# A change to a kernel

A Trainium2 kernel in raw Bass. Each change is traced through the code before it is run; then its result is given, and at the end why.

## The inputs

From the reference program:

~~~python
kernel_name = 'mk_prb_d1_jaxref_r4_1e84d6'
_drawn_inputs = setup_inputs
def setup_inputs(seed: int=0):
    np.random.seed(seed)
    _w = jnp.asarray
    def _L0_attn_setup():
        import jax, jax.numpy as jnp
        import numpy as np
        N_HEADS = 16
        HEAD_DIM = 64
        ROPE_THETA = 10000.0
        EPS = 1e-06
        def _rmsnorm(x, w):
            rms = jnp.sqrt(jnp.mean(jnp.square(x), axis=-1, keepdims=True) + EPS)
            return x / rms * w
        def _rope(x, cos, sin):
            x1, x2 = jnp.split(x, 2, axis=-1)
            return jnp.concatenate([x1 * cos - x2 * sin, x1 * sin + x2 * cos], axis=-1)
        key = jax.random.key(seed)
        ks = jax.random.split(key, 3)
        B, T, C = (2, 512, 256)
        x = jax.random.normal(ks[0], (B, T, C), dtype=jnp.float32)
        wqkv = jax.random.normal(ks[1], (3 * N_HEADS * HEAD_DIM, C), dtype=jnp.float32) * C ** (-0.5)
        wo = jax.random.normal(ks[2], (C, N_HEADS * HEAD_DIM), dtype=jnp.float32) * (N_HEADS * HEAD_DIM) ** (-0.5)
        q_norm_w = jnp.ones((HEAD_DIM,), dtype=jnp.float32)
        k_norm_w = jnp.ones((HEAD_DIM,), dtype=jnp.float32)
        return {'x': x, 'wqkv': wqkv, 'wo': wo, 'q_norm_w': q_norm_w, 'k_norm_w': k_norm_w}
    _L0_attn_in = _L0_attn_setup()
    def _L0_ffn_setup():
        import jax, jax.numpy as jnp
        import numpy as np
        B, S, H, E = (2, 2048, 256, 8)
        SCALE = 0.5
        key = jax.random.key(seed)
        k1, k2 = jax.random.split(key)
        x = jax.random.normal(k1, (B, S, H), dtype=jnp.float32)
        gate_w = jax.random.normal(k2, (E, H), dtype=jnp.float32) * 0.02
        coeff = SCALE * (1.0 + 0.05 * jnp.arange(E, dtype=jnp.float32))
        expert_w = coeff[:, None, None] * jnp.eye(H, dtype=jnp.float32)
        return {'x': x, 'gate_w': gate_w, 'expert_w': expert_w}
    _L0_ffn_in = _L0_ffn_setup()
    _d = {'L0_attn_x': _L0_attn_in['x'], 'L0_attn_wqkv': _L0_attn_in['wqkv'], 'L0_attn_wo': _L0_attn_in['wo'], 'L0_attn_q_norm_w': _L0_attn_in['q_norm_w'], 'L0_attn_k_norm_w': _L0_attn_in['k_norm_w'], 'L0_ffn_gate_w': _L0_ffn_in['gate_w'], 'L0_ffn_expert_w': _L0_ffn_in['expert_w']}
    _x0 = _d['L0_attn_x']
    _d['L0_attn_x'] = jax.random.normal(jax.random.fold_in(jax.random.key(seed), 1), (16, 512, 256), dtype=_x0.dtype)
    del _x0
    return _d
def setup_inputs(seed=0):
    import zlib
    import numpy as np
    out = dict(_drawn_inputs(seed))
    spreads = {'L0_attn_q_norm_w': (1.0, 0.6), 'L0_attn_k_norm_w': (1.0, 0.6)}
    factors = {}
    for name, (base, spread) in spreads.items():
        noise = np.random.default_rng([zlib.crc32(name.encode()), seed]).standard_normal(out[name].shape)
        drawn = base * np.exp(spread * noise) if base else spread * noise
        out[name] = jnp.asarray(drawn.astype(out[name].dtype))
    for name, factor in factors.items():
        out[name] = (out[name] * factor).astype(out[name].dtype)
    return out
~~~

## The kernel

This version passes the check below. Parts that the changes do not touch are left out, as marked.

~~~python
from contextlib import ExitStack
from functools import lru_cache
import numpy as np
import concourse.bass as bass
from concourse import mybir
from concourse.alu_op_type import AluOpType as ALU
ACT = mybir.ActivationFunctionType
AX = mybir.AxisListType
F32 = mybir.dt.float32
F32R = mybir.dt.float32r
BF16 = mybir.dt.bfloat16
U32 = mybir.dt.uint32
I32 = mybir.dt.int32
P = 128
HEADS = 16
D = 64
HEADS_OF_PAIR = 2
PAIRS = HEADS // HEADS_OF_PAIR
SCALE = D ** -0.5
RMS_EPS = 1e-6
LN_EPS = 1e-5
MASKED = -1e30
TERMS = ((0, 0), (0, 1), (1, 0))
ITEMS = (1, 3, 2, 0)
BANKS = 4
GROUP = 2
DEPTH = 3
LAST = (1, 1, 1, 2, 2, 2, 3, 3, 3, 4, 4, 4, 5, 5, 5)
STATS_PAIR = 4
NORM_PAIR = 5
XT_PAIR = 6
START_PAIR = 1
CHOOSE_PAIR = 7
class Seen:
    def __init__(self, eng):
        self.eng, self.n = eng, {}
    def __call__(self, sem, by=1):
        self.n[sem] = self.n.get(sem, 0) + by
        return self.n[sem]
def block_program(nc, x, wqkv_t, wo_t, norm_w, rope_cos, rope_sin, expert_t, out):
    B, T, C = x.shape
    NT = T // P
    NC = C // P
    E = expert_t.shape[2]
    PW = 2 * D
    U = B * PAIRS
    G = B // GROUP
    GT = GROUP * NT
    NS = GT + E - 1
    assert PW == P and E == PAIRS and C == 2 * P and T == 512 and B % GROUP == 0 and GROUP == 2
    x_rows = x.rearrange("b (t p) c -> b p t c", p=P)
    out_rows = out.rearrange("b (t p) c -> b p t c", p=P)
    with ExitStack() as ctx:
        def sb(name, shape, dt=F32):
            return ctx.enter_context(nc.sbuf_tensor(name, shape, dt))
        def sem(name):
            return ctx.enter_context(nc.semaphore(name))
        w_qkv = sb("w_qkv", [P, 2, NC, E + PAIRS * 3 * PW], F32R)
        w_out = sb("w_out", [P, 2, PAIRS, C], F32R)
        t_cos = sb("t_cos", [P, NT, 2, D])
        t_sin = sb("t_sin", [P, NT, 2, D])
        nw = sb("nw", [P, 2, D])
        ident = sb("ident", [P, P])
        ident_b = sb("ident_b", [P, P], BF16)
        mask_b = sb("mask_b", [P, P], BF16)
        counts_i = sb("counts_i", [P, NS], I32)
        tile_no = sb("tile_no", [P, NS])
        thresholds = sb("thresholds", [P, GT])
        tri_b = sb("tri_b", [P, P], BF16)
        ones_b = sb("ones_b", [P, P], BF16)
        before = sb("before", [P, E, E])
        neg_half = sb("neg_half", [P, 2, 4])
        xin = sb("xin", [P, NT, C])
        xn = sb("xn", [P, GROUP, NT, C])
        acc = sb("acc", [P, 4, NT, C])
        xn_t = sb("xn_t", [P, 2, NC, T], F32R)
        ln_stat = sb("ln_stat", [P, NT, 6])
        ln_mv = sb("ln_mv", [P, NT, 2])
        ln_ve = sb("ln_ve", [P, NT])
        ln_rstd = sb("ln_rstd", [P, NT])
        top = sb("top", [P, NT, 8])
        top_i = sb("top_i", [P, NT, 8], U32)
        chosen = sb("chosen", [P, NT])
        onehot = sb("onehot", [P, GT, E])
        onehot_b = sb("onehot_b", [P, (GT + 1) * E], BF16)
        rank = sb("rank", [P, GT + 1, E])
        filled = sb("filled", [P, E, GT])
        tiles_of_e = sb("tiles_of_e", [P, E])
        earlier = sb("earlier", [P, E, E])
        first_tile = sb("first_tile", [P, E])
        end_tile = sb("end_tile", [P, E])
        passed = sb("passed", [P, NS, E])
        tile_expert = sb("tile_expert", [P, NS])
        tile_expert_i = sb("tile_expert_i", [P, 2, NS], I32)
        slot_of_e = sb("slot_of_e", [P, GT, E])
        slot = sb("slot", [P, GT])
        slot_i = sb("slot_i", [P, 2, GT], U32)
        w_tile = sb("w_tile", [P, DEPTH, 2, NC, C], F32R)
        x_rows_s = sb("x_rows_s", [P, DEPTH, C])
        x_cols_s = sb("x_cols_s", [P, DEPTH, 2, NC, P], F32R)
        y_rows_s = sb("y_rows_s", [P, 2, C])
        y_back = sb("y_back", [P, NT, C])
        scores_g = sb("scores_g", [P, NT, E])
        qk_cos = sb("qk_cos", [P, 2, 2 * PW])
        qk_sin = sb("qk_sin", [P, 2, 2 * PW])
        qk_rot = sb("qk_rot", [P, NT, 2 * PW])
        qk_sq = sb("qk_sq", [P, 2, 4, D + 1])
        ss = sb("ss", [P, NT, 4])
        rms_inv = sb("rms_inv", [P, NT, 4])
        v = sb("v", [P, 3, NT, PW])
        q_t = sb("q_t", [P, 2, T], F32R)
        k_t = sb("k_t", [P, 2, T], F32R)
        prob = sb("prob", [P, 2, sum(range(1, NT + 1)) * P])
        prob_t = sb("prob_t", [P, 2, NT, T])
        neg_max = sb("neg_max", [P, NT, 2])
        row_sum = sb("row_sum", [P, 2, NT, 2])
        sum_inv = sb("sum_inv", [P, NT, 2])
        o_t = sb("o_t", [P, 2, 4, T], F32R)
        w_dram = nc.dram_tensor("w_dram", [E, P, 2, NC, C], F32).ap()
        x_dram = [nc.dram_tensor(f"x_dram{n}", [NS * P, C], F32).ap() for n in range(2)]
        y_dram = [nc.dram_tensor(f"y_dram{n}", [NS * P, C], F32).ap() for n in range(2)]
        ps_s = [ctx.enter_context(nc.psum_tensor(f"ps_s{i}", [P, 2, 512], F32)) for i in range(2)]
        ps_g = [ctx.enter_context(nc.psum_tensor(f"ps_g{i}", [P, 512], F32)) for i in range(BANKS)]
        s_consts_pool = sem("s_consts_pool")
        s_tables = sem("s_tables")
        s_x_first = sem("s_x_first")
        s_w_hi = sem("s_w_hi")
        s_iota_dve = sem("s_iota_dve")
        s_pool_self = sem("s_pool_self")
        s_dve_self = sem("s_dve_self")
        s_masks_pe = sem("s_masks_pe")
        w_loaded = [sem(f"w_loaded{i}") for i in range(6)]
        s_w_free = sem("s_w_free")
        s_x_loaded = sem("s_x_loaded")
        s_x_free = sem("s_x_free")
        s_var_pool = sem("s_var_pool")
        s_rstd_dve = sem("s_rstd_dve")
        s_xn_pe = sem("s_xn_pe")
        s_xt = sem("s_xt")
        s_xt_hi = sem("s_xt_hi")
        s_xt_lo = sem("s_xt_lo")
        s_gate = sem("s_gate")
        s_qkv = sem("s_qkv")
        s_sums = sem("s_sums")
        s_v = sem("s_v")
        s_products = sem("s_products")
        s_rot = sem("s_rot")
        s_scaled = sem("s_scaled")
        s_qk_t = sem("s_qk_t")
        s_qk_hi = sem("s_qk_hi")
        s_qk_lo = sem("s_qk_lo")
        s_scores = sem("s_scores")
        s_max = sem("s_max")
        s_prob = sem("s_prob")
        s_pt = sem("s_pt")
        s_prob_t = sem("s_prob_t")
# ... lines 157 to 192 left out
        def live(u):
            return 0 <= u < U
        def pair_of(u):
            return u % PAIRS
        def batch_of(u):
            return u // PAIRS
        def gate_cols(u):
            return E if pair_of(u) == 0 else 0
        def tile(t):
            return slice(t * P, (t + 1) * P)
        def width(k):
            return (ITEMS[k] + 1) * P
        def turns_x(u):
            return pair_of(u) == XT_PAIR and 0 <= batch_of(u) and batch_of(u) + 1 < B
        def ranks_in(u):
            return batch_of(u) // GROUP if live(u) and u % (GROUP * PAIRS) == PAIRS - 1 else None
        def slots_in(u):
            return ranks_in(u - 1)
        @lru_cache(None)
        def sorted_tiles(u):
            found = []
            for g in range(G):
                for s in range(NS):
                    if u == (U - 6 + LAST[s] if g == G - 1 else min(U - 6, g * GROUP * PAIRS + 13 + s)):
                        found.append(g * NS + s)
            return tuple(found)
        def back_in(u):
            for b in range(B):
                g, half = divmod(b, GROUP)
                if u == (U + half if g == G - 1 else g * GROUP * PAIRS + 28 + 3 * half):
                    return b
            return None
        def added_in(u):
            for b in range(B):
                g, half = divmod(b, GROUP)
                if u == (U + 1 + half if g == G - 1 else min(U, g * GROUP * PAIRS + 30 + 3 * half)):
                    return b
            return None
        def projection(u):
            if not 3 <= u < U + 3:
                return None
            return divmod(u - 3, 2)
        def prob_at(k):
            return sum(width(n) for n in range(k))
        def narrow(k):
            return ITEMS[k] <= 1
        def pt_parts(k):
            return ((0, 2),) if narrow(k) else ((0, 1), (1, 2))
        def pt_count(u, k, part):
            return sum(len(pt_parts(n)) for n in range(NT)) * u + sum(len(pt_parts(n)) for n in range(k)) + part + 1
# ... lines 243 to 273 left out
        def uses_until(u):
            return NC if u < -1 else uses_until(u - 1) + len(uses(u - 1))
        def g_bank(u, use):
            return (uses_until(u) + uses(u).index(use)) % BANKS
        def qkv_bank(u, t):
            return g_bank(u - 1 if t >= 3 else u - 2, f"qkv{t}")
        def qk_bank(u, n):
            return g_bank(u - 1, ("kt", "qt")[n])
        def xt_bank(b, c):
            return g_bank((b - 1) * PAIRS + XT_PAIR, f"xt{c}") if b else c
        def row_parts(b):
            return (slice(0, 2), slice(2, NT)) if b == B - 1 else (slice(0, NT),)
        def scatters(u):
            for n in range(3):
                g = slots_in(u - 1 - n)
                if g is not None and g < G - 1:
                    return g, range(3 * n, min(3 * n + 3, GT))
            for n in range(2):
                g = slots_in(u - n)
                if g == G - 1:
                    return g, range(NT * n, NT * n + NT)
            return None
        def gathers(u):
            found = []
            for n in range(2):
                b = back_in(u - n)
                if b is not None and b < B - GROUP:
                    found.append((b, range(2 * n, 2 * n + 2)))
                elif b is not None and n == 0:
                    found.append((b, range(NT)))
            return found
        def gathered(b):
            return xn[:, b % GROUP, :, :] if b >= B - GROUP else y_back[:, :, :]
        def back_sem(b):
            return (s_y_last[b % GROUP], 16 * NT) if b >= B - GROUP else (s_y_back[b % 2], NT * loads(b))
        def loads(i, of=2):
            return 16 * (i // of + 1)
        staged = (prob_t[:, :, :, :].rearrange("p a t n -> p (a t n)"), prob[:, :, :].rearrange("p h n -> p (h n)"),
                  acc[:, 0:2, :, :].rearrange("p a t c -> p (a t c)"))
        def weight_chunks():
            stop = (0, E + 3 * PW, E + PAIRS * 3 * PW // 2, E + PAIRS * 3 * PW)
            places = ((0, 0), (0, stop[1]), (0, 2 * stop[1]), (0, stop[1] + stop[2]), (1, 0), (2, 0))
            for n, (to, at) in enumerate(places):
                c, first, last = n % NC, stop[n // NC], stop[n // NC + 1]
                yield w_qkv[:, :, c, first:last], wqkv_t[:, c, first:last], staged[to][:, at:at + last - first]
        wo_raw = acc[:, 2:4, :, :].rearrange("p a t (n c) -> p (a t n) c", c=C)
        we_raw = y_back[:, :, :].rearrange("p (n k) c -> p n k c", n=2)
        @block.sync
        def _(sp):
            sp.dma_start(xin[:, :, :], x_rows[0]).then_inc(s_x_first, 16)
            for n, (dst, src, raw) in enumerate(weight_chunks()):
                if n == 2:
                    for dst, table in ((nw[:, :, :], norm_w), (t_cos[:, :, 0, :], rope_cos), (t_sin[:, :, 0, :], rope_sin)):
                        sp.dma_start(dst, table).then_inc(s_consts_pool, 16)
                sp.dma_start(raw, src).then_inc(w_loaded[n], 16)
            sp.dma_start(wo_raw, wo_t).then_inc(s_wo_loaded, 16)
            sp.wait_ge(s_x_zero, 1)
            for n in range(2):
                sp.dma_start(x_dram[n].rearrange("(s p) c -> p s c", p=P),
                             xn[:, 1, 0:1, :].to_broadcast([P, NS, C])).then_inc(s_zeroed, 16)
            for e in range(2):
                sp.dma_start(we_raw[:, e, :, :], expert_t[:, :, e, :]).then_inc(s_we_loaded[e], 16)
            def fetch(i):
                g, s = divmod(i, NS)
                if i >= DEPTH:
                    sp.wait_ge(s_xs_t, i - DEPTH + 1)
                    sp.wait_ge(s_expert, i - DEPTH + 1)
                sp.wait_ge(s_scattered, 16 * GT * (g + 1))
                sp.dma_start(x_rows_s[:, i % DEPTH, :], x_dram[g % 2][s * P:(s + 1) * P, :])\
                    .then_inc(s_xs_loaded[i % DEPTH], 16)
                sp.wait_ge(s_tiles, g + 1)
                for n in range(2):
                    sp.wait_ge(s_we_stored[n], 16 * E // 2)
                e = sp.value_load(tile_expert_i[0:1, g % 2, s:s + 1], min_val=0, max_val=E - 1)
                sp.dma_start(w_tile[:, i % DEPTH, :, :, :].rearrange("p a c n -> p (a c n)").bitcast(F32),
                             w_dram[bass.ds(e, 1), :, :, :, :].rearrange("e p a c n -> p (e a c n)"))\
                    .then_inc(s_w_tile[i % DEPTH], 16)
            def store(i):
                g, s = divmod(i, NS)
                sp.wait_ge(s_ys, i + 1)
                sp.dma_start(y_dram[g % 2][s * P:(s + 1) * P, :], y_rows_s[:, i % 2, :]).then_inc(s_y_stored[i % 2], 16)
            def unit(u):
                if 0 <= u < E:
                    sp.wait_ge(s_we_split, u + 1)
                    sp.dma_start(w_dram[u], w_tile[:, u % 2, :, :, :].bitcast(F32)).then_inc(s_we_stored[u % 2], 16)
                    if u + 2 < E:
                        sp.dma_start(we_raw[:, u % 2, :, :], expert_t[:, :, u + 2, :]).then_inc(s_we_loaded[u % 2], 16)
                b = batch_of(u)
                if live(u) and pair_of(u) == START_PAIR and b + 1 < B:
                    sp.wait_ge(s_x_free, b + 1)
                    sp.dma_start(xin[:, :, :], x_rows[b + 1]).then_inc(s_x_loaded, 16)
                if u == E + 2:
                    for i in range(DEPTH):
                        fetch(i)
                for i in sorted_tiles(u):
                    store(i)
                    if i + DEPTH < G * NS:
                        fetch(i + DEPTH)
                b = added_in(u)
                if b is not None:
                    for n, rows in enumerate(row_parts(b)):
                        sp.wait_ge(s_y_added, b + 1 + n)
                        sp.dma_start(out_rows[b][:, rows, :], acc[:, b % 4, rows, :]).then_inc(s_out_stored[b % 2], 16)
            for u in units:
                unit(u)
            for n in range(2):
                sp.wait_ge(s_out_stored[n], 16 * (B // 2 + n))
        @block.gpsimd
        def _(pool):
            seen = Seen(pool)
            pool.memset(ident[:, :], 0.0)
            pool.memset(ident_b[:, :], 0.0)
            pool.memset(mask_b[:, :], 0.0)
            pool.memset(tri_b[:, :], 0.0)
            pool.memset(ones_b[:, :], 1.0)
            pool.memset(before[:, :, :], 0.0)
            pool.memset(onehot_b[:, GT * E:], 0.0)
            pool.memset(xn[:, 1, 0, :], 0.0).then_inc(s_x_zero, 1)
            pool.memset(neg_half[:, :, :], -0.5)
            pool.memset(qk_sq[:, :, :, D:D + 1], D * RMS_EPS)
            pool.iota(counts_i[:, :], [[1, NS]], base=0, channel_multiplier=0).then_inc(s_pool_self, 1)
            pool.wait_ge(s_pool_self, seen(s_pool_self))
            for m in (ident, ident_b):
                pool.affine_select(out=m[:, :], in_=m[:, :], compare_op=ALU.not_equal, fill=1.0,
                                   base=0, pattern=[[-1, P]], channel_multiplier=1)
            pool.affine_select(out=mask_b[:, :], in_=mask_b[:, :], compare_op=ALU.is_ge, fill=MASKED,
                               base=0, pattern=[[-1, P]], channel_multiplier=1)
            pool.affine_select(out=tri_b[:, :], in_=tri_b[:, :], compare_op=ALU.is_ge, fill=1.0,
                               base=0, pattern=[[-1, P]], channel_multiplier=1).then_inc(s_masks_pe, 1)
            pool.affine_select(out=before[:, :, :], in_=before[:, :, :], compare_op=ALU.is_ge, fill=1.0,
                               base=0, pattern=[[-1, E], [1, E]], channel_multiplier=0)
            pool.tensor_copy(tile_no[:, :], counts_i[:, :]).then_inc(s_iota_dve, 1)
            def row_deviations(b):
                pool.wait_ge(s_var_pool, b + 1)
                pool.tensor_tensor(ln_rstd[:, :], ln_ve[:, :], neg_half[:, 0, :], ALU.pow).then_inc(s_rstd_dve, 1)
            def rotate(u, t):
                cos, sin, rot = [y.rearrange("p (h two d) -> p h two d", two=2, d=D // 2)
                                 for y in (qk_cos[:, t % 2, :], qk_sin[:, t % 2, :], qk_rot[:, t, :])]
                pool.wait_ge(s_products, NT * u + t + 1)
                for a in range(2):
                    r = pool.tensor_tensor(rot[:, :, a, :], cos[:, :, a, :], sin[:, :, 1 - a, :], ALU.add)
                r.then_inc(s_rot, 1)
            def scale(u, ts):
                pool.wait_ge(s_sums, NT * u + ts[-1] + 1)
                pool.tensor_tensor(rms_inv[:, ts[0]:ts[-1] + 1, :], ss[:, ts[0]:ts[-1] + 1, :], neg_half[:, :, :],
                                   ALU.pow).then_inc(s_pool_self, 1)
                pool.wait_ge(s_pool_self, seen(s_pool_self))
                for t in ts:
                    rot = qk_rot[:, t, :].rearrange("p (n d) -> p n d", d=D)
                    r = pool.tensor_tensor(rot, rot, rms_inv[:, t, :].unsqueeze(2).to_broadcast([P, 4, D]), ALU.mult)
                return r
            def scatter_rows(g, ts):
                pool.wait_ge(s_slots, g + 1)
                if g == 0 and ts.start == 0:
                    pool.wait_ge(s_zeroed, 32)
                for t in ts:
                    pool.indirect_dma_start(x_dram[g % 2], bass.IndirectOffsetOnAxis(ap=slot_i[:, g % 2, t:t + 1], axis=0),
                                            xn[:, t // NT, t % NT, :], None).then_inc(s_scattered, 16)
            def gather_rows(b, ts):
                g, half = divmod(b, GROUP)
                for n in range(2):
                    pool.wait_ge(s_y_stored[n], 16 * ((NS * (g + 1) + 1 - n) // 2))
                if 1 <= b < B - GROUP:
                    pool.wait_ge(s_y_added, b)
                for t in ts:
                    at = slot_i[:, g % 2, half * NT + t:half * NT + t + 1]
                    pool.indirect_dma_start(gathered(b)[:, t, :], None, y_dram[g % 2],
                                            bass.IndirectOffsetOnAxis(ap=at, axis=0)).then_inc(back_sem(b)[0], 16)
            def unit(u):
                if live(u + 1):
                    if u >= 0:
                        pool.wait_ge(s_qk_t, 2 * (u + 1))
                    rotate(u + 1, 0)
                    rotate(u + 1, 1)
                    scale(u + 1, (0, 1))
                    rotate(u + 1, 2)
                    rotate(u + 1, 3)
                    scale(u + 1, (2, 3)).then_inc(s_scaled, 1)
                if live(u) and pair_of(u) == STATS_PAIR and batch_of(u) + 1 < B:
                    row_deviations(batch_of(u) + 1)
                if scatters(u):
                    scatter_rows(*scatters(u))
                for b, ts in gathers(u):
                    gather_rows(b, ts)
            row_deviations(0)
            pool.wait_ge(s_consts_pool, 48)
            pool.tensor_scalar(nw[:, 0, :], nw[:, 0, :], SCALE * D, None, ALU.mult)
            for table in (t_cos, t_sin):
                r = pool.tensor_copy(table[:, :, 1, :], table[:, :, 0, :])
            r.then_inc(s_pool_self, 1)
            pool.wait_ge(s_pool_self, seen(s_pool_self))
            for table in (t_cos, t_sin):
                for t in range(NT):
                    r = pool.tensor_tensor(table[:, t, :, :], table[:, t, :, :], nw[:, :, :], ALU.mult)
            r.then_inc(s_tables, 1)
            for u in units:
                unit(u)
        @block.scalar
        def _(act):
            def take_xt(b):
                for c in range(NC):
                    act.wait_ge(s_xt, NC * b + c + 1)
                    act.activation(xn_t[:, 0, c, :], ps_g[xt_bank(b, c)][:, :], ACT.Copy).then_inc(s_xt_hi, 1)
            def take_qkv(u, t):
                gate = gate_cols(u)
                ps = ps_g[qkv_bank(u, t)][:, gate:]
                n = NT * u + t
                act.wait_ge(s_qkv, n + 1)
                if n >= 2:
                    act.wait_ge(s_sums, n - 1)
                act.activation(qk_sq[:, t % 2, :, 0:D], ps[:, 0:2 * PW].rearrange("p (n d) -> p n d", d=D), ACT.Square)
                if gate:
                    act.activation(scores_g[:, t, :], ps_g[qkv_bank(u, t)][:, 0:E], ACT.Copy).then_inc(s_gate, 1)
                act.activation(v[:, u % 3, t, :], ps[:, 2 * PW:3 * PW], ACT.Copy).then_inc(s_v, 1)
            def take_qk(u):
                for n, dst in enumerate((k_t, q_t)):
                    act.wait_ge(s_qk_t, 2 * u + n + 1)
                    act.activation(dst[:, 0, :], ps_g[qk_bank(u, n)][:, :], ACT.Copy).then_inc(s_qk_hi, 1)
            def softmax(u, k):
                i, w, n = ITEMS[k], width(k), NT * u + k
                act.wait_ge(s_max, n + 1)
                if n == 0:
                    act.wait_ge(s_w_free, 6)
                for h in range(HEADS_OF_PAIR):
                    r = act.activation(prob[:, h, prob_at(k):prob_at(k) + w], ps_s[n % 2][:, h, 0:w], ACT.Exp, bias=neg_max[:, i, h:h + 1],
                                       scale=1.0, accum_out=row_sum[:, u % 2, k, h:h + 1])
                    r.then_inc(s_prob, 1)
            def take_pt(u, k):
                i, w = ITEMS[k], width(k)
                if u == 0 and k == 0:
                    act.wait_ge(s_w_free, 4)
                for part, (h0, h1) in enumerate(pt_parts(k)):
                    act.wait_ge(s_pt, pt_count(u, k, part))
                    act.activation(prob_t[:, h0:h1, 0:i + 1, tile(i)],
                                   ps_g[g_bank(u + k // 2, f"pt{k}.{part}")][:, 0:(h1 - h0) * w].rearrange("p (h j q) -> p h j q",
                                                                                                 h=h1 - h0, q=P),
                                   ACT.Copy).then_inc(s_prob_t, 1)
            def scale_probs(u, k):
                n, w = NT * u + k, width(k)
                act.wait_ge(s_inv, 2 * u + k // 2 + 1)
                for h in range(HEADS_OF_PAIR):
                    r = act.activation(prob[:, h, prob_at(k):prob_at(k) + w], prob[:, h, prob_at(k):prob_at(k) + w], ACT.Copy, scale=sum_inv[:, k, h:h + 1])
                r.then_inc(s_narrow, 1)
            def split_weights(n):
                act.wait_ge(s_wo_loaded, 16)
                act.activation(w_out[:, 0, n, :], wo_raw[:, n, :], ACT.Copy)
                act.wait_ge(s_we_loaded[n % 2], loads(n))
                if n >= 2:
                    act.wait_ge(s_we_stored[n % 2], loads(n - 2))
                act.activation(w_tile[:, n % 2, 0, :, :], we_raw[:, n % 2, :, :], ACT.Copy).then_inc(s_split_hi, 1)
            def take_o(u):
                act.wait_ge(s_o, u + 1)
                act.activation(o_t[:, 0, u % 4, :], ps_g[g_bank(u + 1, "o")][:, :], ACT.Copy).then_inc(s_o_hi, 1)
            def take_xs(u, i):
                act.wait_ge(s_xs_t, i + 1)
                act.activation(x_cols_s[:, i % DEPTH, 0, :, :].rearrange("p c t -> p (c t)"), ps_g[g_bank(u, f"xs{i}")][:, 0:C],
                               ACT.Copy).then_inc(s_xs_hi, 1)
            def take_ys(u, i):
                act.wait_ge(s_expert, i + 1)
                if i >= 2:
                    act.wait_ge(s_y_stored[i % 2], loads(i - 2))
                act.activation(y_rows_s[:, i % 2, :], ps_g[g_bank(u, f"ex{i}")][:, 0:C], ACT.Copy).then_inc(s_ys, 1)
# ... lines 536 to 573 left out
                    take_qkv(u + 2, 1)
                if live(u):
                    softmax(u, 3)
                if live(u + 2):
                    take_qkv(u + 2, 2)
                if live(u):
                    scale_probs(u, 3)
                    take_pt(u, 1)
            def high_weights(n):
                dst, src, raw = tuple(weight_chunks())[n]
                act.wait_ge(w_loaded[n], 16)
                act.activation(dst[:, 0, :], raw, ACT.Copy).then_inc(s_w_hi, 1)
            high_weights(0)
            high_weights(1)
            take_xt(0)
            for u in units:
                unit(u)
        @block.tensor
        def _(pe):
            until = [() for _ in range(BANKS)]
            def bank(i, *released):
                for sem, n in until[i]:
                    pe.wait_ge(sem, n)
                until[i] = released
                return ps_g[i]
            def product(ps, lhs, rhs, parts):
                for c in parts:
                    for a, b in TERMS:
                        r = pe.matmul(ps, lhs(a, c), rhs(b, c), start=(c == parts[0] and (a, b) == TERMS[0]),
                                      stop=(c == parts[-1] and (a, b) == TERMS[-1]))
                return r
            def transpose_xn(b):
                pe.wait_ge(s_xn_pe, b + 1)
                for c in range(NC):
                    ps = bank(xt_bank(b, c), (s_xt_lo, NC * b + c + 1))
                    for t in range(NT):
                        r = pe.transpose(ps[:, tile(t)], xn[:, b % GROUP, t, tile(c)], ident[:, :])
                    r.then_inc(s_xt, 1)
            def qkv(u, t):
                b, gate = batch_of(u), gate_cols(u)
                at = E - gate + pair_of(u) * 3 * PW
                if pair_of(u) == 0 and t == 0:
                    pe.wait_ge(s_xt_lo, NC * (b + 1))
                if u in (1, PAIRS // 2) and t == 0:
                    pe.wait_ge(s_w_free, 4 if u == 1 else 6)
                n = NT * u + t
                product(bank(qkv_bank(u, t), (s_products, n + 1))[:, 0:gate + 3 * PW], lambda a, c: xn_t[:, a, c, tile(t)],
                        lambda w, c: w_qkv[:, w, c, at:at + gate + 3 * PW], range(NC)).then_inc(s_qkv, 1)
            def transpose_xs(u, i):
                pe.wait_ge(s_xs_loaded[i % DEPTH], loads(i, DEPTH))
                ps = bank(g_bank(u, f"xs{i}"), (s_xs_lo, i + 1))
                for c in range(NC):
                    r = pe.transpose(ps[:, tile(c)], x_rows_s[:, i % DEPTH, tile(c)], ident[:, :])
                r.then_inc(s_xs_t, 1)
            def expert(u, i):
                pe.wait_ge(s_xs_lo, i + 1)
                pe.wait_ge(s_w_tile[i % DEPTH], loads(i, DEPTH))
                product(bank(g_bank(u, f"ex{i}"), (s_ys, i + 1))[:, 0:C], lambda a, c: x_cols_s[:, i % DEPTH, a, c, :],
                        lambda w, c: w_tile[:, i % DEPTH, w, c, :], range(NC)).then_inc(s_expert, 1)
            def ranks(u):
                g, n = ranks_in(u), (GT + 1) * E
                pe.wait_ge(s_onehot, GROUP * (g + 1))
                ps = bank(g_bank(u, "rank"), (s_rank_taken, g + 1))
                pe.matmul(ps[:, 0:n], tri_b[:, :], onehot_b[:, :], start=True, stop=False, skip_group_check=True)
                for back in range(1, GT + 1):
                    r = pe.matmul(ps[:, back * E:n], ones_b[:, :], onehot_b[:, 0:n - back * E], start=False,
                                  stop=(back == GT), skip_group_check=True)
                r.then_inc(s_rank, 1)
            def project(u):
                group, half = projection(u)
                pe.wait_ge(s_o_lo, 2 * group + 2)
                pe.wait_ge(s_wo_split, pair_of(2 * group) + 2)
                ps = bank(g_bank(u, "proj"), (s_proj_added, u - 2))
                for t in (2 * half, 2 * half + 1):
                    r = product(ps[:, (t % 2) * C:(t % 2 + 1) * C], lambda a, n: o_t[:, a, (2 * group + n) % 4, tile(t)],
                                lambda w, n: w_out[:, w, pair_of(2 * group + n), :], range(2))
                r.then_inc(s_proj, 1)
            def transpose_qk(u):
                pe.wait_ge(s_scaled, u + 1)
                for n in range(2):
                    ps = bank(qk_bank(u, n), (s_qk_lo, 2 * u + n + 1))
                    for t in range(NT):
                        r = pe.transpose(ps[:, tile(t)], qk_rot[:, t, tile(1 - n)], ident[:, :])
                    r.then_inc(s_qk_t, 1)
            def scores(u, k0):
                n0 = NT * u + k0
                if k0 == 0:
                    pe.wait_ge(s_qk_lo, 2 * (u + 1))
                if n0 >= 2:
                    pe.wait_ge(s_prob, 2 * n0)
                for n in (n0, n0 + 1):
                    i = ITEMS[n - NT * u]
                    for h in range(HEADS_OF_PAIR):
                        pe.matmul(ps_s[n % 2][:, h, tile(i)], ident_b[:, :], mask_b[:, :], start=True, stop=False,
                                  skip_group_check=True)
                for n in (n0, n0 + 1):
                    i, w = ITEMS[n - NT * u], width(n - NT * u)
                    for m, (a, b) in enumerate(TERMS):
                        for h in range(HEADS_OF_PAIR):
                            rows = slice(h * D, (h + 1) * D)
                            r = pe.matmul(ps_s[n % 2][:, h, 0:w], q_t[rows, a, tile(i)], k_t[rows, b, 0:w],
                                          start=False, stop=(m == 2), skip_group_check=True)
                    r.then_inc(s_scores, 1)
            def transpose_probs(u, k):
                n = NT * u + k
                pe.wait_ge(s_narrow if narrow(k) else s_wide, 2 * u + k // 2 + 1)
                for part, (h0, h1) in enumerate(pt_parts(k)):
                    ps = bank(g_bank(u + k // 2, f"pt{k}.{part}"), (s_prob_t, pt_count(u, k, part)))
                    for h in range(h0, h1):
                        for j in range(ITEMS[k] + 1):
                            r = pe.transpose(ps[:, tile((h - h0) * (ITEMS[k] + 1) + j)], prob[:, h, prob_at(k) + j * P:prob_at(k) + (j + 1) * P], ident[:, :])
                    r.then_inc(s_pt, 1)
            def values(u):
                pe.wait_ge(s_prob_t, pt_count(u, NT - 1, 0))
                ps = bank(g_bank(u + 1, "o"), (s_o_lo, u + 1))
                for j in range(NT):
                    for h in range(HEADS_OF_PAIR):
                        rows = slice(h * D, (h + 1) * D)
                        r = pe.matmul(ps[rows, j * P:], v[:, u % 3, j, rows], prob_t[:, h, j, j * P:],
                                      start=(j == 0), stop=(j == NT - 1), skip_group_check=True)
                r.then_inc(s_o, 1)
            def unit(u):
                tiles = sorted_tiles(u)
                if live(u):
                    scores(u, 0)
                if live(u - 1):
                    transpose_probs(u - 1, 2)
                    transpose_probs(u - 1, 3)
                for i in tiles[0:2]:
                    transpose_xs(u, i)
                if live(u + 1):
                    qkv(u + 1, 3)
                if live(u - 1):
                    values(u - 1)
                for i in tiles[0:1]:
                    expert(u, i)
                for i in tiles[2:3]:
                    transpose_xs(u, i)
                if live(u):
                    scores(u, 2)
                for i in tiles[1:3]:
                    expert(u, i)
                if turns_x(u):
                    transpose_xn(batch_of(u) + 1)
                if projection(u):
                    project(u)
                if live(u + 1):
                    transpose_qk(u + 1)
                if live(u + 2):
                    qkv(u + 2, 0)
                if live(u):
                    transpose_probs(u, 0)
                if live(u + 2):
                    qkv(u + 2, 1)
                    qkv(u + 2, 2)
                if ranks_in(u) is not None:
                    ranks(u)
                if live(u):
                    transpose_probs(u, 1)
            pe.wait_ge(s_masks_pe, 1)
            transpose_xn(0)
            pe.wait_ge(s_w_free, 2)
            for u in units:
                unit(u)
        @block.vector
        def _(dve):
            seen = Seen(dve)
            def own(r):
                r.then_inc(s_dve_self, 1)
                dve.wait_ge(s_dve_self, seen(s_dve_self))
            def row_stats(b):
                if b >= 1:
                    dve.wait_ge(s_x_loaded, 16 * b)
                for t in range(NT):
                    r = dve.bn_stats(ln_stat[:, t, :], xin[:, t, :])
                own(r)
                for t in range(NT):
                    r = dve.bn_aggr(ln_mv[:, t, :], ln_stat[:, t, :])
                own(r)
                dve.tensor_scalar(ln_ve[:, :], ln_mv[:, :, 1], LN_EPS, None, ALU.add).then_inc(s_var_pool, 1)
            def normalise_x(b):
                dve.wait_ge(s_rstd_dve, b + 1)
                if b == 1:
                    dve.wait_ge(s_zeroed, 32)
                if b >= GROUP:
                    dve.wait_ge(s_scattered, 16 * GT * (b // GROUP))
                for t in range(NT):
                    r = dve.tensor_scalar(xn[:, b % GROUP, t, :], xin[:, t, :], ln_mv[:, t, 0:1], ln_rstd[:, t:t + 1],
                                          ALU.subtract, ALU.mult)
                r.then_inc(s_xn_pe, 1)
            def take_xt(b):
                for c in range(NC):
                    dve.wait_ge(s_xt_hi, NC * b + c + 1)
                    dve.tensor_tensor(xn_t[:, 1, c, :], ps_g[xt_bank(b, c)][:, :],
                                      xn_t[:, 0, c, :].bitcast(F32), ALU.subtract).then_inc(s_xt_lo, 1)
            def start_rows(b):
                if b >= 4:
                    dve.wait_ge(s_out_stored[b % 2], loads(b - 4))
                dve.tensor_tensor(acc[:, b % 4, :, :], xin[:, :, :], xn[:, b % GROUP, :, :], ALU.add).then_inc(s_x_free, 1)
            def choose(b):
# ... lines 774 to 780 left out
                own(dve.tensor_copy(chosen[:, :], top_i[:, :, 0]))
                at = b % GROUP * NT
                for t in range(NT):
                    r = dve.tensor_scalar(onehot[:, at + t, :], tile_no[:, 0:E], chosen[:, t:t + 1], None, ALU.is_equal)
                own(r)
                dve.tensor_copy(onehot_b[:, at * E:(at + NT) * E], onehot[:, at:at + NT, :].rearrange("p t e -> p (t e)"))\
                    .then_inc(s_onehot, 1)
            def take_rank(u):
                g = ranks_in(u)
                dve.wait_ge(s_rank, g + 1)
                dve.tensor_copy(rank[:, :, :].rearrange("p t e -> p (t e)"), ps_g[g_bank(u, "rank")][:, 0:(GT + 1) * E])\
                    .then_inc(s_rank_taken, 1)
# ... lines 793 to 805 left out
            def find_tiles(g):
                own(dve.tensor_tensor(end_tile[:, :], first_tile[:, :], tiles_of_e[:, :], ALU.add))
                own(dve.tensor_tensor(passed[:, :, :], tile_no[:, :].unsqueeze(2).to_broadcast([P, NS, E]),
                                      end_tile[:, :].unsqueeze(1).to_broadcast([P, NS, E]), ALU.is_ge))
                own(dve.tensor_reduce(tile_expert[:, :], passed[:, :, :], AX.X, ALU.add))
                own(dve.tensor_scalar(tile_expert[:, :], tile_expert[:, :], float(E - 1), None, ALU.min))
                dve.tensor_copy(tile_expert_i[:, g % 2, :], tile_expert[:, :]).then_inc(s_tiles, 1)
            def take_xs(u, i):
                dve.wait_ge(s_xs_hi, i + 1)
                dve.tensor_tensor(x_cols_s[:, i % DEPTH, 1, :, :].rearrange("p c t -> p (c t)"),
                                  ps_g[g_bank(u, f"xs{i}")][:, 0:C],
                                  x_cols_s[:, i % DEPTH, 0, :, :].rearrange("p c t -> p (c t)").bitcast(F32), ALU.subtract)\
                    .then_inc(s_xs_lo, 1)
            def add_experts(b, rows):
                dve.wait_ge(*back_sem(b))
                dve.wait_ge(s_proj_added, PAIRS * b + (PAIRS if rows.stop == NT else PAIRS - 1))
                dve.tensor_tensor(acc[:, b % 4, rows, :], acc[:, b % 4, rows, :], gathered(b)[:, rows, :], ALU.add)\
                    .then_inc(s_y_added, 1)
            def split_weights(n):
                dve.wait_ge(s_split_hi, n + 1)
                dve.tensor_tensor(w_out[:, 1, n, :], wo_raw[:, n, :], w_out[:, 0, n, :].bitcast(F32), ALU.subtract)\
                    .then_inc(s_wo_split, 1)
                dve.tensor_tensor(w_tile[:, n % 2, 1, :, :], we_raw[:, n % 2, :, :], w_tile[:, n % 2, 0, :, :].bitcast(F32),
                                  ALU.subtract).then_inc(s_we_split, 1)
            def rope_products(u, t):
                n, gate = NT * u + t, gate_cols(u)
                dve.wait_ge(s_v, n + 1)
                if n >= 2:
                    dve.wait_ge(s_rot, n - 1)
                src = ps_g[qkv_bank(u, t)][:, gate:gate + 2 * PW].rearrange("p (n h d) -> p n h d", n=2, h=2)
                for dst, table in ((qk_cos, t_cos), (qk_sin, t_sin)):
                    r = dve.tensor_tensor(dst[:, t % 2, :].rearrange("p (n h d) -> p n h d", n=2, h=2), src,
                                          table[:, t, :, :].unsqueeze(2).to_broadcast([P, 2, 2, D]), ALU.mult)
                r.then_inc(s_products, 1)
                dve.tensor_reduce(ss[:, t, :], qk_sq[:, t % 2, :, :], AX.X, ALU.add).then_inc(s_sums, 1)
            def take_qk(u):
                for n, dst in enumerate((k_t, q_t)):
                    dve.wait_ge(s_qk_hi, 2 * u + n + 1)
                    dve.tensor_tensor(dst[:, 1, :], ps_g[qk_bank(u, n)][:, :], dst[:, 0, :].bitcast(F32), ALU.subtract)\
                        .then_inc(s_qk_lo, 1)
            def row_max(u, k):
                i, w = ITEMS[k], width(k)
                dve.wait_ge(s_scores, NT * u + k + 1)
                dve.tensor_reduce(neg_max[:, i, :], ps_s[(NT * u + k) % 2][:, :, 0:w], AX.X, ALU.max, negate=True).then_inc(s_max, 1)
            def scale_probs(u, k0):
                dve.wait_ge(s_prob, 2 * (NT * u + k0 + 2))
                dve.reciprocal(sum_inv[:, k0:k0 + 2, :], row_sum[:, u % 2, k0:k0 + 2, :]).then_inc(s_inv, 1)
                dve.wait_ge(s_inv, 2 * u + k0 // 2 + 1)
                for k in (k0, k0 + 1):
                    if not narrow(k):
                        n, w = NT * u + k, width(k)
                        for h in range(HEADS_OF_PAIR):
                            r = dve.tensor_scalar(prob[:, h, prob_at(k):prob_at(k) + w], prob[:, h, prob_at(k):prob_at(k) + w], sum_inv[:, k, h:h + 1], None,
                                                  ALU.mult)
                        r.then_inc(s_wide, 1)
            def take_o(u):
                dve.wait_ge(s_o_hi, u + 1)
                dve.tensor_tensor(o_t[:, 1, u % 4, :], ps_g[g_bank(u + 1, "o")][:, :], o_t[:, 0, u % 4, :].bitcast(F32), ALU.subtract)\
                    .then_inc(s_o_lo, 1)
            def take_projection(u):
                group, half = projection(u)
                b, i = batch_of(2 * group), g_bank(u, "proj")
                rows = slice(2 * half, 2 * half + 2)
                dve.wait_ge(s_proj, u - 2)
                if u >= 5:
                    dve.wait_ge(s_proj_added, u - 4)
                dve.tensor_tensor(acc[:, b % 4, rows, :], ps_g[i][:, :].rearrange("p (t c) -> p t c", c=C),
                                  acc[:, b % 4, rows, :], ALU.add).then_inc(s_proj_added, 1)
            def unit(u):
                tiles = sorted_tiles(u)
# ... lines 876 to 915 left out
                if b is not None:
                    for rows in row_parts(b):
                        add_experts(b, rows)
                if live(u + 1):
                    take_qk(u + 1)
# ... lines 921 to 933 left out
            def low_weights(n):
                dst, src, raw = tuple(weight_chunks())[n]
                dve.wait_ge(s_w_hi, n + 1)
                dve.tensor_tensor(dst[:, 1, :], raw, dst[:, 0, :].bitcast(F32), ALU.subtract)\
                    .then_inc(s_w_free, 1)
# ... lines 939 to 947 left out
            for u in units:
                unit(u)
def rope_tables(T, half):
    f = np.float32
    expo = (np.arange(0, 2 * half, 2, dtype=f) / f(2 * half)).astype(np.float64)
    inv = (1.0 / (10000.0 ** expo).astype(f).astype(np.float64)).astype(f)
    ang = (np.arange(T, dtype=f)[:, None] * inv).astype(np.float64)
    return np.cos(ang).astype(f), np.sin(ang).astype(f)
def kernel(**inputs):
# ... lines 957 to 959 left out
    B, T, C = x.shape
# ... lines 961 to 977 left out
    arrays = {f"in_{k}": np.ascontiguousarray(a) for k, a in arrays.items()}
    nc = bacc.Bacc("TRN2", target_bir_lowering=False, num_devices=1)
    args = [nc.dram_tensor(k, a.shape, mybir.dt.from_np(a.dtype), kind="ExternalInput").ap() for k, a in arrays.items()]
    args.append(nc.dram_tensor("out", x.shape, F32, kind="ExternalOutput").ap())
# ... lines 982 to 985 left out
~~~

## The check

Each version is built for the chip and then run in the instruction-level simulator with its race detector on. The run must end, and the outputs must be finite and agree with the reference within bounds. A version can fail by a data race, a semaphore race, a deadlock, NaN or inf, wrong values, a read of memory that it has not written, or a refusal by the build. The simulator fills memory that was never written with NaN and refuses most reads of bytes that still belong to an earlier tile.

## Change 1, to the kernel above

~~~diff
--- before.py
+++ after.py
@@ -63,6 +63,8 @@
         ident = sb("ident", [P, P])
         ident_b = sb("ident_b", [P, P], BF16)
         mask_b = sb("mask_b", [P, P], BF16)
+        ident_x = sb("ident_x", [P, P], BF16)
+        mask_x = sb("mask_x", [P, P], BF16)
         counts_i = sb("counts_i", [P, NS], I32)
         tile_no = sb("tile_no", [P, NS])
         thresholds = sb("thresholds", [P, GT])
@@ -384,6 +386,8 @@
             pool.memset(ident[:, :], 0.0)
             pool.memset(ident_b[:, :], 0.0)
             pool.memset(mask_b[:, :], 0.0)
+            pool.memset(ident_x[:, :], 0.0)
+            pool.memset(mask_x[:, :], 0.0)
             pool.memset(tri_b[:, :], 0.0)
             pool.memset(ones_b[:, :], 1.0)
             pool.memset(before[:, :, :], 0.0)
@@ -398,6 +402,17 @@
                                    base=0, pattern=[[-1, P]], channel_multiplier=1)
             pool.affine_select(out=mask_b[:, :], in_=mask_b[:, :], compare_op=ALU.is_ge, fill=MASKED,
                                base=0, pattern=[[-1, P]], channel_multiplier=1)
+            pool.affine_select(out=ident_x[:, 0:D], in_=ident_x[:, 0:D], compare_op=ALU.not_equal, fill=1.0,
+                               base=-D, pattern=[[-1, D]], channel_multiplier=1)
+            pool.affine_select(out=ident_x[:, D:P], in_=ident_x[:, D:P], compare_op=ALU.not_equal, fill=1.0,
+                               base=0, pattern=[[-1, D]], channel_multiplier=1)
+            pool.affine_select(out=mask_x[:, 0:D], in_=mask_x[:, 0:D], compare_op=ALU.is_ge, fill=MASKED,
+                               base=-D, pattern=[[-1, D]], channel_multiplier=1)
+            pool.affine_select(out=mask_x[:, D:P], in_=mask_x[:, D:P], compare_op=ALU.is_ge, fill=MASKED,
+                               base=0, pattern=[[-1, D]], channel_multiplier=1).then_inc(s_pool_self, 1)
+            pool.wait_ge(s_pool_self, seen(s_pool_self))
+            pool.affine_select(out=mask_x[:, D:P], in_=mask_x[:, D:P], compare_op=ALU.is_ge, fill=MASKED,
+                               base=D - 1, pattern=[[0, D]], channel_multiplier=-1)
             pool.affine_select(out=tri_b[:, :], in_=tri_b[:, :], compare_op=ALU.is_ge, fill=1.0,
                                base=0, pattern=[[-1, P]], channel_multiplier=1).then_inc(s_masks_pe, 1)
             pool.affine_select(out=before[:, :, :], in_=before[:, :, :], compare_op=ALU.is_ge, fill=1.0,
@@ -661,11 +676,14 @@
                     pe.wait_ge(s_qk_lo, 2 * (u + 1))
                 if n0 >= 2:
                     pe.wait_ge(s_prob, 2 * n0)
-                for n in (n0, n0 + 1):
-                    i = ITEMS[n - NT * u]
-                    for h in range(HEADS_OF_PAIR):
-                        pe.matmul(ps_s[n % 2][:, h, tile(i)], ident_b[:, :], mask_b[:, :], start=True, stop=False,
-                                  skip_group_check=True)
+                for half in range(2):
+                    for n in (n0, n0 + 1):
+                        at = ITEMS[n - NT * u] * P
+                        for h in range(HEADS_OF_PAIR):
+                            ident_h, mask_h = (ident_b, mask_b) if h == half else (ident_x, mask_x)
+                            rows = slice(h * D, (h + 1) * D)
+                            pe.matmul(ps_s[n % 2][:, h, at + half * D:at + P], ident_h[rows, :], mask_h[rows, half * D:P],
+                                      start=(half == 0), stop=False, skip_group_check=True)
                 for n in (n0, n0 + 1):
                     i, w = ITEMS[n - NT * u], width(n - NT * u)
                     for m, (a, b) in enumerate(TERMS):
~~~

### Trace

1. The hunks, in order.
- Hunk 1 allocates `ident_x` and `mask_x`, each [128, 128] BF16 in SBUF.
- Hunk 2 adds two Pool memsets to 0.0, one on each new tensor.
- Hunk 3 adds five Pool `affine_select` calls: two on `ident_x` (columns 0:64, 64:128), three on `mask_x`, with one new increment and wait on `s_pool_self` before the fifth.
- Hunk 4 replaces the four K=128 mask matmuls of `scores` by eight K=64 ones into `ps_s[n % 2][:, h, ...]`, with `start=(half == 0)`. No wait is removed.

2. Space. Growth is 2 × 256 B = 512 B per partition. Floats per partition of the large tensors: `w_qkv` 4·3080 = 12320, `w_out` 4096, `t_cos`/`t_sin` 1024, `xin` 1024, `xn` 2048, `acc` 4096, `xn_t` 2048, `w_tile` 3072, `x_rows_s` 768, `x_cols_s` 1536, `y_rows_s` 512, `y_back` 1024, `qk_cos`/`qk_sin` 1024, `qk_rot` 1024, `qk_sq` 520, `v` 1536, `q_t`/`k_t` 2048, `prob` 2560, `prob_t` 4096, `o_t` 4096: 50472 floats, 201,888 B. Small ones: `nw` 512, `ident` 512, four BF16 squares 1024, `onehot_b` 144, and about 850 floats (3,400 B): near 5,600 B. Total about 207,500 B, 208,000 B with the change, against roughly 208 KiB = 212,992 B by the Trainium skill, "SBUF — State Buffer". About 4.9 KiB remain before padding; it fits.

3. Who writes the new tensors before they are read? The memsets precede `pool.iota(...).then_inc(s_pool_self, 1)` and `pool.wait_ge(s_pool_self, seen(s_pool_self))`, value 1, so they stand under that wait. The selects are in place on the same partitions. The two `mask_x[:, D:P]` selects touch the same bytes; the fourth increments to 2 and the new wait asks for `seen` = 2. Later waits take their values from `seen`, so they shift by one together: 3 after the table copies. Only Pool uses this semaphore, and each increment is waited for before the next.

4. PE's first read. PE waits `pe.wait_ge(s_masks_pe, 1)`, incremented on the `tri_b` select, which follows all five new selects. The fifth select has no increment of its own. Each Q7 core runs its queue in order on its own 16 partitions and the `tri_b` select completes only when all eight cores have finished, so the earlier writes are covered.

5. Table contents. The select keeps the input where the comparison of base + multiplier·p + pattern with 0 holds, and fills elsewhere (`mask_b`: p − j ≥ 0 kept, fill for j > p).
- `ident_x[:, 0:64]`: p − 64 − j = 0, so 1 at [64 + j, j].
- `ident_x[:, 64:128]`: p − j' = 0, so 1 at [j', 64 + j'].
- `mask_x[:, 0:64]`: 0 where p − 64 ≥ j; rows 64:128 hold the triangle.
- `mask_x[:, 64:128]`: 0 where p ≥ j'; then 63 − p ≥ 0 kept, so rows 64:128 become MASKED. Rows 0:64 hold the triangle.

6. The four products, out[m, c] = Σ ident_h[k, m]·mask_h[k, c].
- half 0, h 0: `ident_b[0:64]` puts `mask_b[0:64, 0:128]` on query rows 0:64; rows 64:128 get 0.
- half 1, h 0: `ident_x[0:64]` maps k to row 64 + k, with `mask_x[0:64, 64:128]`: 0 where k ≥ j', the triangle of the lower right block, added to columns 64:128.
- half 0, h 1: `ident_x[64:128]` maps k to row k − 64, with `mask_x[64:128, 0:128]`: triangle, then all MASKED. That is the top half.
- half 1, h 1: `ident_b[64:128]` with `mask_b[64:128, 64:128]`: lower right triangle.
The lower left block stays 0. Both heads receive the full causal mask; shapes are 128 or 64 columns on both sides.

7. Written-bits. Each `ps_s[.][:, h, :]` is 512 fp32, one bank: four banks per call. For u = 0, k0 = 0: n = 0 has at = 128, n = 1 has at = 384; for k0 = 2: n = 2 has at = 256, n = 3 has at = 0. Each bank gets exactly one `start=True`, at half 0, with M = 128, so all four quadrants are cleared (the Trainium skill, "PSUM — Partial Sum Buffer"). It sets the bits of columns at:at+128. Half 1 adds onto at+64:at+128, adding 0 to the top rows. The score matmuls then overwrite columns 0:at and add onto the diagonal tile. The last unit, u = 127, repeats the same pattern with n = 508 to 511. Values agree with the old ones.

8. Row tiles. The same page warns that two TensorE writes from different row tiles of one tiling mode into one bank collide. Before the change the mask matmul used all 128 rows and the scores used `rows = slice(h * D, (h + 1) * D)` into bank h. After it, `rows` follows h in the mask matmuls too: bank h = 0 is written from partitions 0:64 only and bank h = 1 from 64:128 only, which is what the crossed tables are for. Neighbouring matmuls of different row tiles (h = 0, h = 1) target different banks. `ident_h[rows, :]` and `mask_h[rows, ...]` start on the same partition, 0 or 64, a legal tile row. The other `ps_s` accesses are DVE and ACT reads.

9. Cross-engine order on `ps_s`. `pe.wait_ge(s_prob, 2 * n0)` still precedes every mask write: for n0 = 2 it asks for 4, both Exp reads of items 0 and 1, each behind `s_max`. For n0 = 0 nothing has read the banks. `s_scores` stays on the last score matmul, and matmuls complete in program order per the Trainium skill, "TensorE: Matmul & The Clock Gate". Banks of `ps_g` are untouched, so the unprinted `uses` does not bear on this.

10. Weighing. Space fits, tables are correct, each bank has one start and one row tile, semaphore counts stay consistent. The riskiest new access is the half 1 accumulation from a 64-row tile into a bank just started; `rows = slice(h * D, (h + 1) * D)` keeps it on the same row tile and `start=(half == 0)` keeps the bits set. The forecast is a pass.

Verdict before the run: it passes the check (chance of passing: 88 in 100).

### Result

The version passed the check. It also gave the right result on a Trainium2 chip.

## Why change 1 passed

A near version failed with a data race:

~~~text
PsumBankConflict: PSUM bank conflict (core 0): PE WRITE(ps_s0) and the earlier PE WRITE(ps_s0) both use PSUM bank 0, partitions 0-31, and nothing orders them: the earlier instruction is PE instruction #59 and engine PE is only synchronized with PE instructions through #40. PSUM collision: two Tensor Engine matmuls from different row tiles (stationary operands at SBUF partitions 0 and 64, tiling mode 64x128) write the same PSUM bank quadrant (partitions 0-127 and 0-127) without ordering. The PE array runs different row tiles of one tiling mode concurrently; on trn2 this is NRT error 1004 (PSUM_COLLISION) at 4 or more fp32 columns per matmul and silently wrong sums at 1-2 columns.
[cut]
~~~

From that version to this one:

~~~diff
--- before.py
+++ after.py
@@ -681,6 +681,6 @@
                         at = ITEMS[n - NT * u] * P
                         for h in range(HEADS_OF_PAIR):
-                            ident_h, mask_h = ((ident_b, mask_b), (ident_x, mask_x))[h]
-                            rows = slice((h ^ half) * D, (h ^ half) * D + D)
+                            ident_h, mask_h = (ident_b, mask_b) if h == half else (ident_x, mask_x)
+                            rows = slice(h * D, (h + 1) * D)
                             pe.matmul(ps_s[n % 2][:, h, at + half * D:at + P], ident_h[rows, :], mask_h[rows, half * D:P],
                                       start=(half == 0), stop=False, skip_group_check=True)
~~~

The easiest place to break is the PSUM bank that each K=64 mask matmul writes. Each `ps_s[n % 2][:, h, ...]` is 512 fp32, one bank. The deciding rule is in the message and in the Trainium skill, "PSUM — Partial Sum Buffer", which agree: two matmuls from different row tiles of one tiling mode must not write one bank quadrant unordered, and PE program order does not separate them.

`rows = slice(h * D, (h + 1) * D)` keeps this right. Bank h=0 is written only from partitions 0:64 and bank h=1 only from 64:128, by the mask and score matmuls alike. `(ident_b, mask_b) if h == half else (ident_x, mask_x)` supplies the crossed tables, so both heads still get the full triangle.

The near version had `rows = slice((h ^ half) * D, (h ^ half) * D + D)`. By hand its products are the same mask, but the h=0 bank of `ps_s0` is written from partition 0 at half 0 and from partition 64 at half 1, with no wait between. That fits "stationary operands at SBUF partitions 0 and 64, tiling mode 64x128"; instruction #59 is likely the half 0 matmul. The near version on a chip: not run. This version was also right on the chip.

The trace in hindsight. Step 8 decided it: it tied each bank to one row tile through `rows`, one of the two lines in which the near version differs. Steps 5 to 7 closed the values and the written-bits. The space sum recounts to 208,012 B against about 208 KiB; step 2 left padding open, and the build settles that it fits. Step 3's "Only Pool uses this semaphore" rested partly on left-out lines of the other engines. Step 4's reliance on per-core order for the fifth select, which carries no increment, drew no race report.

To carry over. When a K=128 matmul is split into K=64 matmuls, list for each PSUM bank the start partition of the stationary operand of every matmul that writes it between waits. Writers of one tiling mode from different row tiles need separate banks or quadrants, or a wait or an explicit drain between them.
